# A change to a kernel

A Trainium2 kernel in raw Bass. Each change is traced through the code before it is run; then its result is given, and at the end why.

## The inputs

From the reference program:

~~~python
kernel_name = 'mk_adj_resnorm_d2_adj_r2_97ec63'
~~~

The reference program's inputs, by name, type and shape:

~~~text
x: float32 [4096, 512]
adj: float32 [4096, 4096]
L0_gnn_key: float32 [4096, 512]
L0_gnn_value: float32 [4096, 512]
L0_gnn_Wq: float32 [512, 512]
L0_gnn_bq: float32 [512]
L0_gnn_Wk: float32 [512, 512]
L0_gnn_bk: float32 [512]
L0_gnn_Wv: float32 [512, 512]
L0_gnn_bv: float32 [512]
L0_gnn_Wm: float32 [512, 512]
L0_gnn_bm: float32 [512]
L1_gnn_W: float32 [512, 512]
L1_gnn_b: float32 [512]
~~~

## The kernel

This version passes the check below. Parts that the changes do not touch are left out, as marked.

~~~python
import concourse.bass as bass
from concourse import mybir
from contextlib import ExitStack
fp32 = mybir.dt.float32
f32r = mybir.dt.float32r
fp16 = mybir.dt.float16
bf16 = mybir.dt.bfloat16
ALU = mybir.AluOpType
ACT = mybir.ActivationFunctionType
AX = mybir.AxisListType
HI, LO = 0, 1
PASSES = ((HI, HI), (LO, HI), (HI, LO))
def wait(eng, sem, value):
    if not isinstance(value, int) or value > 0:
        eng.wait_ge(sem, value)
def attention_then_aggregation(nc, x, adj, key, value, wq, bq, wk, bk, wv, bv, wm, bm, w1, b1, out):
    N, D = x.shape
    P = 128
    KD = D // P
    NT = N // P
    HALF = N // 2
    MT = HALF // P
    C = 512
    MC = HALF // C
    TC = C // P
    SCALE = 1.0 / float(N) ** 0.5
    EPS_SCORE = 1e-5
    MASKED = -1e9
    EPS_LN = 1e-5
    ctx = ExitStack()
    def sb(scope, name, shape, dt):
        return scope.enter_context(nc.sbuf_tensor(name, shape, dt))
    def sem(name):
        return ctx.enter_context(nc.semaphore(name))
    t_dram = nc.dram_tensor("t_dram", [NT, P, 2 * D], fp32).ap()
    kt_dram = nc.dram_tensor("kt_dram", [P, 2, KD, HALF], fp32).ap()
    vp_dram = nc.dram_tensor("vp_dram", [P, 2, MT, D], fp32).ap()
    o_dram = nc.dram_tensor("o_dram", [N, D], fp32).ap()
    adj_bf = nc.dram_tensor("adj_bf", [N, N], bf16).ap()
    z_dram = nc.dram_tensor("z_dram", [N, D], fp32).ap()
    with ctx:
        ps = ctx.enter_context(nc.psum_tensor("ps", [P, 8, C], fp32))
        ident = sb(ctx, "ident", [P, P], fp32)
        c_all = sb(ctx, "c_all", [P, NT], fp32)
# ... lines 45 to 49 left out
        KT = sb(resident, "KT", [P, 2, KD, HALF], f32r)
        VP = sb(resident, "VP", [P, 2, MT, D], f32r)
        prep = resident.enter_context(ExitStack())
        Aq = sb(prep, "Aq", [P, 2, KD, D], f32r)
        Wvm = sb(prep, "Wvm", [P, 2, KD, D], f32r)
        bq_k = sb(prep, "bq_k", [P, D], fp32)
        bk_q = sb(prep, "bk_q", [P, D], fp32)
        bqbk = sb(prep, "bqbk", [P, 1], fp32)
        raw = ExitStack()
        wa = sb(raw, "wa", [P, KD, D], fp32)
        wb = sb(raw, "wb", [P, KD, D], fp32)
        wc = sb(raw, "wc", [P, KD, D], fp32)
        wd = sb(raw, "wd", [P, KD, D], fp32)
        bcol = sb(raw, "bcol", [P, 3, KD], fp32)
        brep = sb(raw, "brep", [P, 3, KD, P], fp32)
# ... lines 65 to 70 left out
        s_rmm, s_rout = sem("bias_rows_made"), sem("bias_rows_out")
# ... lines 72 to 74 left out
        with nc.Block() as block:
            @block.gpsimd
            def _(pool):
                nc.gpsimd.memset(ident[:, :], 0.0).then_inc(s_ident, 1)
                nc.gpsimd.memset(ones[:, :], 1.0).then_inc(s_one, 1)
                pool.wait_ge(s_ident, 1)
                nc.gpsimd.affine_select(out=ident[:, :], in_=ident[:, :], compare_op=ALU.not_equal, fill=1.0,
                                        base=0, pattern=[[-1, P]], channel_multiplier=1).then_inc(s_ident, 1)
            @block.sync
            def _(sp):
                for e in range(KD):
                    sp.dma_start(wa[:, e, :], wq[e * P:(e + 1) * P, :]).then_inc(s_w[e], 16)
                    sp.dma_start(wb[:, e, :], wk[e * P:(e + 1) * P, :]).then_inc(s_w[e], 16)
                with nc.allow_non_contiguous_dma(reason="three bias vectors, once"):
                    for n, b in enumerate((bq, bk, bv)):
                        sp.dma_start(bcol[:, n, :], b.rearrange("(k p) -> p k", p=P)).then_inc(s_bc, 16)
                sp.dma_start(bias_o[:, :], bm.rearrange("(a n) -> a n", a=1).to_broadcast([P, D])).then_inc(s_bm, 16)
                sp.dma_start(wc[:, :, :], wv.rearrange("(e p) d -> p e d", p=P)).then_inc(s_wv, 16)
                sp.dma_start(wd[:, :, :], wm.rearrange("(o p) e -> p o e", p=P)).then_inc(s_wm, 16)
            @block.tensor
            def _(pe):
                for e in range(KD):
                    pe.wait_ge(s_w[e], 32)
                    for d in range(KD):
                        last = nc.tensor.matmul(ps[:, d, :], wa[:, e, d * P:(d + 1) * P], wb[:, e, :],
                                                start=(e == 0), stop=(e == KD - 1))
                        if e == KD - 1:
                            last.then_inc(s_amm, 1)
                pe.wait_ge(s_rep, 3)
                for bank, b, w in ((4, 0, wb), (5, 1, wa)):
                    for e in range(KD):
                        last = nc.tensor.matmul(ps[:, bank, :], brep[:, b, e, :], w[:, e, :],
                                                start=(e == 0), stop=(e == KD - 1))
                    last.then_inc(s_rmm, 1)
                for e in range(KD):
                    last = nc.tensor.matmul(ps[:, 6, 0:1], brep[:, 0, e, :], bcol[:, 1, e:e + 1],
                                            start=(e == 0), stop=(e == KD - 1))
                last.then_inc(s_rmm, 1)
                pe.wait_ge(s_wm, 16)
                pe.wait_ge(s_wv, 16)
                pe.wait_ge(s_ident, 2)
                pe.wait_ge(s_alo, KD)
                for e in range(KD):
                    for o in range(KD):
                        last = nc.tensor.transpose(ps[:, e, o * P:(o + 1) * P], wd[:, o, e * P:(e + 1) * P], ident[:, :])
                    last.then_inc(s_wmt, 1)
                pe.wait_ge(s_wmc, KD)
                pe.wait_ge(s_rout, 3)
                for d in range(KD):
                    for e in range(KD):
                        last = nc.tensor.matmul(ps[:, 4 + d, :], wc[:, e, d * P:(d + 1) * P], wb[:, e, :],
                                                start=(e == 0), stop=(e == KD - 1))
                    last.then_inc(s_vmm, 1)
                for e in range(KD):
                    last = nc.tensor.matmul(ps[:, 0, :], brep[:, 2, e, :], wb[:, e, :],
                                            start=(e == 0), stop=(e == KD - 1))
                last.then_inc(s_bmm, 1)
            @block.scalar
            def _(act):
                act.wait_ge(s_bc, 48)
                act.wait_ge(s_one, 1)
                for b in range(3):
                    for e in range(KD):
                        last = nc.scalar.activation(brep[:, b, e, :], ones[:, :], ACT.Copy, scale=bcol[:, b, e:e + 1])
                    last.then_inc(s_rep, 1)
                for d in range(KD):
                    act.wait_ge(s_amm, d + 1)
                    nc.scalar.activation(Aq[:, HI, d, :], ps[:, d, :], ACT.Copy, scale=SCALE).then_inc(s_ahi, 1)
                act.wait_ge(s_rmm, 3)
                for e in range(KD):
                    act.wait_ge(s_wmt, e + 1)
                    nc.scalar.activation(wb[:, e, :], ps[:, e, :], ACT.Copy).then_inc(s_wmc, 1)
                for d in range(KD):
                    act.wait_ge(s_vmm, d + 1)
                    nc.scalar.activation(Wvm[:, HI, d, :], ps[:, 4 + d, :], ACT.Copy).then_inc(s_vhi, 1)
            @block.vector
            def _(dve):
                for d in range(KD):
                    dve.wait_ge(s_ahi, d + 1)
                    nc.vector.scalar_tensor_tensor(out=Aq[:, LO, d, :], in0=ps[:, d, :], scalar=SCALE,
                                                   in1=Aq[:, HI, d, :].bitcast(fp32), op0=ALU.mult,
                                                   op1=ALU.subtract).then_inc(s_alo, 1)
                dve.wait_ge(s_rmm, 3)
                nc.vector.tensor_scalar(bq_k[:, :], ps[:, 4, :], SCALE, None, ALU.mult).then_inc(s_rout, 1)
                nc.vector.tensor_scalar(bk_q[:, :], ps[:, 5, :], SCALE, None, ALU.mult).then_inc(s_rout, 1)
                nc.vector.tensor_scalar(bqbk[:, :], ps[:, 6, 0:1], SCALE, None, ALU.mult).then_inc(s_rout, 1)
                for d in range(KD):
                    dve.wait_ge(s_vhi, d + 1)
                    nc.vector.tensor_tensor(Wvm[:, LO, d, :], ps[:, 4 + d, :], Wvm[:, HI, d, :].bitcast(fp32),
                                            ALU.subtract).then_inc(s_vlo, 1)
                dve.wait_ge(s_bmm, 1)
                dve.wait_ge(s_bm, 16)
                nc.vector.tensor_tensor(bias_o[:, :], ps[:, 0, :], bias_o[:, :], ALU.add).then_inc(s_bout, 1)
        raw.close()
        work = ExitStack()
        rows_a = sb(work, "rows_a", [P, 2, D], fp32)
        rows_b = sb(work, "rows_b", [P, 2, D], fp32)
        srcT = sb(work, "srcT", [P, 2, 2, D], f32r)
        t_full = sb(work, "t_full", [P, 2, D], fp32)
        t_split = sb(work, "t_split", [P, 2, 2 * D], f32r)
        c_tmp = sb(work, "c_tmp", [P, 2], fp32)
        xu = sb(work, "xu", [P, D], fp32)
        a_in = [sem("a_in%d" % b) for b in range(2)]
        b_in = [sem("b_in%d" % b) for b in range(2)]
        k_tr, k_hi, k_lo = sem("k_tr"), sem("k_hi"), sem("k_lo")
        v_tr, vt_hi, vt_lo = sem("v_tr"), sem("vt_hi"), sem("vt_lo")
        v_mm, vp_hi, vp_lo = sem("v_mm"), sem("vp_hi"), sem("vp_lo")
        kt_st, vp_st = sem("kt_st"), sem("vp_st")
        x_tr, xt_hi, xt_lo = sem("x_tr"), sem("xt_hi"), sem("xt_lo")
        c_sum, c_out = sem("c_sum"), sem("c_out")
        t_mm, t_add, t_tr, t_hi, t_lo = [sem(n) for n in ("t_mm", "t_add", "t_tr", "t_hi", "t_lo")]
        t_st = [sem("t_st%d" % b) for b in range(2)]
        BA, BB, BC = 0, 2, 4
        def transposes(bank, source, slot):
            for k in range(KD):
                last = nc.tensor.transpose(ps[:, bank, k * P:(k + 1) * P], source[:, slot, k * P:(k + 1) * P], ident[:, :])
            return last
        def project(bank, slot, w):
            n = 0
            for s, m in PASSES:
                for k in range(KD):
                    last = nc.tensor.matmul(ps[:, bank, :], srcT[:, slot, s, k * P:(k + 1) * P], w[:, m, k, :],
                                            start=(n == 0), stop=(n == 3 * KD - 1))
                    n += 1
            return last
        with nc.Block() as block:
            @block.sync
            def _(sp):
                def kv_loads(i, section):
                    half = (1 - section) * HALF
                    for b in range(2):
                        g = section * MT + 2 * i + b
                        wait(sp, k_tr, g - 1)
                        sp.dma_start(rows_a[:, b, :], key[bass.ds(half + (2 * i + b) * P, P), :]).then_inc(a_in[b], 16)
                        wait(sp, v_tr, g - 1)
                        sp.dma_start(rows_b[:, b, :], value[bass.ds(half + (2 * i + b) * P, P), :]).then_inc(b_in[b], 16)
                def x_loads(i):
                    for b in range(2):
                        g = 2 * i + b
                        wait(sp, x_tr, g - 1)
                        wait(sp, c_sum, g - 1)
                        sp.dma_start(rows_a[:, b, :], x[bass.ds(g * P, P), :]).then_inc(a_in[b], 16)
                kv_loads(0, 0)
                with sp.Fori(1, MT // 2) as i:
                    kv_loads(i, 0)
                sp.wait_ge(k_tr, MT)
                x_loads(0)
                sp.wait_ge(vp_lo, MT)
                with sp.Fori(1, NT // 2) as i:
                    sp.dma_start(vp_dram[:, :, bass.ds(i - 1, 1), :],
                                 VP[:, :, bass.ds(i - 1, 1), :].bitcast(fp32)).then_inc(vp_st, 16)
                    x_loads(i)
                sp.dma_start(vp_dram[:, :, MT - 1, :], VP[:, :, MT - 1, :].bitcast(fp32)).then_inc(vp_st, 16)
                sp.wait_ge(x_tr, NT)
                sp.wait_ge(c_sum, NT)
                kv_loads(0, 1)
                with sp.Fori(1, MT // 2) as i:
                    kv_loads(i, 1)
            @block.tensor
            def _(pe):
                def kv_project(g, b):
                    pe.wait_ge(vt_lo, g + 1)
                    wait(pe, vp_lo, g - 1)
                    project(BC + b, b, Wvm).then_inc(v_mm, 1)
                def kv_step(i, section, first):
                    for b in range(2):
                        g = section * MT + 2 * i + b
                        pe.wait_ge(a_in[b], 16 * (section * (MT // 2 + NT // 2) + i + 1))
                        wait(pe, k_lo, g - 1)
                        transposes(BA + b, rows_a, b).then_inc(k_tr, 1)
                        pe.wait_ge(b_in[b], 16 * (section * MT // 2 + i + 1))
                        wait(pe, vt_lo, g - 1)
                        transposes(BB + b, rows_b, b).then_inc(v_tr, 1)
                        if not (first and b == 0):
                            kv_project(g - 1, 1 - b)
                def kv(section):
                    for i in range(2):
                        kv_step(i, section, i == 0)
                    with pe.Fori(2, MT // 2) as i:
                        kv_step(i, section, False)
                    kv_project((section + 1) * MT - 1, 1)
                def x_step(g, b, i):
                    if i is not None:
                        pe.wait_ge(a_in[b], 16 * (MT // 2 + i + 1))
                        wait(pe, xt_lo, g - 1)
                        transposes(BA + b, rows_a, b).then_inc(x_tr, 1)
                    if not isinstance(g, int) or 1 <= g <= NT:
                        pe.wait_ge(xt_lo, g)
                        wait(pe, t_add, g - 2)
                        project(BC + 1 - b, 1 - b, Aq).then_inc(t_mm, 1)
                    if not isinstance(g, int) or g >= 2:
                        pe.wait_ge(t_add, g - 1)
                        wait(pe, t_lo, g - 3)
                        transposes(BB + b, t_full, b).then_inc(t_tr, 1)
                pe.wait_ge(s_ident, 2)
                kv(0)
                pe.wait_ge(k_lo, MT)
                pe.wait_ge(vp_lo, MT)
                for i in range(2):
                    for b in range(2):
                        x_step(2 * i + b, b, i)
                with pe.Fori(2, NT // 2) as i:
                    for b in range(2):
                        x_step(2 * i + b, b, i)
                for b in range(2):
                    x_step(NT + b, b, None)
                pe.wait_ge(xt_lo, NT)
                pe.wait_ge(t_add, NT)
                pe.wait_ge(t_lo, NT)
                kv(1)
            @block.scalar
            def _(act):
                def kv_value_out(g, tile, b):
                    act.wait_ge(v_mm, g + 1)
                    nc.scalar.activation(VP[:, HI, tile, :], ps[:, BC + b, :], ACT.Copy).then_inc(vp_hi, 1)
                def kv_step(i, section, first):
                    for b in range(2):
                        tile = 2 * i + b
                        g = section * MT + tile
                        act.wait_ge(k_tr, g + 1)
                        nc.scalar.activation(KT[:, HI, :, bass.ts(tile, P)],
                                             ps[:, BA + b, :].rearrange("p (k n) -> p k n", n=P),
                                             ACT.Copy).then_inc(k_hi, 1)
                        act.wait_ge(v_tr, g + 1)
                        wait(act, v_mm, g - 1)
                        nc.scalar.activation(srcT[:, b, HI, :], ps[:, BB + b, :], ACT.Copy).then_inc(vt_hi, 1)
                        if not (first and b == 0):
                            kv_value_out(g - 1, tile - 1, 1 - b)
                def kv(section):
                    for i in range(2):
                        kv_step(i, section, i == 0)
                    with act.Fori(2, MT // 2) as i:
                        kv_step(i, section, False)
                    kv_value_out((section + 1) * MT - 1, MT - 1, 1)
                def x_step(g, b, inside):
                    if inside:
                        act.wait_ge(x_tr, g + 1)
                        wait(act, t_mm, g - 1)
                        nc.scalar.activation(srcT[:, b, HI, :], ps[:, BA + b, :], ACT.Copy).then_inc(xt_hi, 1)
                    if not isinstance(g, int) or g >= 2:
                        act.wait_ge(t_tr, g - 1)
                        return True
                    return False
                kv(0)
                act.wait_ge(v_mm, MT)
                for b in range(2):
                    x_step(b, b, True)
                for b in range(2):
                    x_step(2 + b, b, True)
                    nc.scalar.activation(t_split[:, b, 0:D], ps[:, BB + b, :], ACT.Copy).then_inc(t_hi, 1)
                with act.Fori(2, NT // 2) as i:
                    for b in range(2):
                        x_step(2 * i + b, b, True)
                        act.wait_ge(t_st[b], 16 * (i - 1))
                        nc.scalar.activation(t_split[:, b, 0:D], ps[:, BB + b, :], ACT.Copy).then_inc(t_hi, 1)
                for b in range(2):
                    x_step(NT + b, b, False)
                    act.wait_ge(t_st[b], 16 * (NT // 2 - 1))
                    nc.scalar.activation(t_split[:, b, 0:D], ps[:, BB + b, :], ACT.Copy).then_inc(t_hi, 1)
                act.wait_ge(kt_st, 16 * 2 * KD * MC)
                act.wait_ge(vp_st, 16 * MT)
                kv(1)
            @block.vector
            def _(dve):
                def kv_value_out(g, tile, b):
                    dve.wait_ge(vp_hi, g + 1)
                    nc.vector.tensor_tensor(VP[:, LO, tile, :], ps[:, BC + b, :], VP[:, HI, tile, :].bitcast(fp32),
                                            ALU.subtract).then_inc(vp_lo, 1)
                def kv_step(i, section, first):
                    for b in range(2):
                        tile = 2 * i + b
                        g = section * MT + tile
                        dve.wait_ge(k_hi, g + 1)
                        nc.vector.tensor_tensor(KT[:, LO, :, bass.ts(tile, P)],
                                                ps[:, BA + b, :].rearrange("p (k n) -> p k n", n=P),
                                                KT[:, HI, :, bass.ts(tile, P)].bitcast(fp32),
                                                ALU.subtract).then_inc(k_lo, 1)
                        dve.wait_ge(vt_hi, g + 1)
                        nc.vector.tensor_tensor(srcT[:, b, LO, :], ps[:, BB + b, :], srcT[:, b, HI, :].bitcast(fp32),
                                                ALU.subtract).then_inc(vt_lo, 1)
                        if not (first and b == 0):
                            kv_value_out(g - 1, tile - 1, 1 - b)
                def kv(section):
                    for i in range(2):
                        kv_step(i, section, i == 0)
                    with dve.Fori(2, MT // 2) as i:
                        kv_step(i, section, False)
                    kv_value_out((section + 1) * MT - 1, MT - 1, 1)
                def x_step(g, b, i):
                    if i is not None:
                        dve.wait_ge(xt_hi, g + 1)
                        nc.vector.tensor_tensor(srcT[:, b, LO, :], ps[:, BA + b, :], srcT[:, b, HI, :].bitcast(fp32),
                                                ALU.subtract).then_inc(xt_lo, 1)
                        wait(dve, c_out, g - 1)
                        nc.vector.tensor_tensor_reduce(out=xu[:, :], in0=rows_a[:, b, :], in1=bk_q[:, :], scale=1.0,
                                                       scalar=bqbk[:, 0:1], op0=ALU.mult, op1=ALU.add,
                                                       accum_out=c_tmp[:, b:b + 1]).then_inc(c_sum, 1)
                    if not isinstance(g, int) or 1 <= g <= NT:
                        dve.wait_ge(t_mm, g)
                        wait(dve, t_tr, g - 2)
                        nc.vector.tensor_tensor(t_full[:, 1 - b, :], ps[:, BC + 1 - b, :], bq_k[:, :],
                                                ALU.add).then_inc(t_add, 1)
                    if i is not None:
                        dve.wait_ge(c_sum, g + 1)
                        nc.vector.tensor_copy(c_all[:, bass.ds(g, 1)], c_tmp[:, b:b + 1]).then_inc(c_out, 1)
                    if not isinstance(g, int) or g >= 2:
                        dve.wait_ge(t_hi, g - 1)
                        nc.vector.tensor_tensor(t_split[:, b, D:2 * D], ps[:, BB + b, :],
                                                t_split[:, b, 0:D].bitcast(fp32), ALU.subtract).then_inc(t_lo, 1)
                kv(0)
                for i in range(2):
                    for b in range(2):
                        x_step(2 * i + b, b, i)
                with dve.Fori(2, NT // 2) as i:
                    for b in range(2):
                        x_step(2 * i + b, b, i)
                for b in range(2):
                    x_step(NT + b, b, None)
                kv(1)
            @block.gpsimd
            def _(pool):
                for c in range(MC):
                    pool.wait_ge(k_lo, TC * (c + 1))
                    for s in (HI, LO):
                        for k in range(KD):
                            pool.dma_start(kt_dram[:, s, k, c * C:(c + 1) * C],
                                           KT[:, s, k, c * C:(c + 1) * C].bitcast(fp32)).then_inc(kt_st, 16)
                with pool.Fori(0, NT // 2) as i:
                    for b in range(2):
                        pool.wait_ge(t_lo, 2 * i + b + 1)
                        pool.dma_start(t_dram[2 * i + b, :, :], t_split[:, b, :].bitcast(fp32)).then_inc(t_st[b], 16)
                for b in range(2):
                    pool.wait_ge(t_st[b], 16 * (NT // 2))
        work.close()
        prep.close()
        work = ExitStack()
# ... lines 411 to 445 left out
        BS, BP, BO = 0, 4, 6
        with nc.Block() as block:
            @block.sync
            def _(sp):
                def loads(g, n, b, half):
                    wait(sp, s_mm, MC * (g - 1))
                    sp.dma_start(t_in[:, b, :, :].rearrange("p s d -> p (s d)").bitcast(fp32), t_dram[n, :, :])\
                      .then_inc(q_in[b], 16)
# ... lines 454 to 457 left out
                def loads_x_o(n, b):
                    sp.dma_start(x_in[:, b, :], x[bass.ds(n * P, P), :]).then_inc(xo_in[b], 16)
                    sp.dma_start(o_in[:, b, :], o_dram[bass.ds(n * P, P), :]).then_inc(xo_in[b], 16)
                def store(g, n, b, half):
                    sp.wait_ge(o_out, g + 1)
                    dst = z_dram if half == 1 else o_dram
                    sp.dma_start(dst[bass.ds(n * P, P), :], z_out[:, b, :]).then_inc(o_st[b], 16)
                for n in range(3):
                    loads(n, n, n % 2, 0)
# ... lines 467 to 473 left out
                for c in range(MC):
                    sp.wait_ge(s_mm, MC * (NT - 1) + c + 1)
                    sp.dma_start(KT[:, :, :, c * C:(c + 1) * C].rearrange("p s k n -> p (s k) n").bitcast(fp32),
                                 kt_dram[:, :, :, c * C:(c + 1) * C].rearrange("p s k n -> p (s k) n"))\
# ... lines 478 to 482 left out
                for c in range(MC):
                    if c == 2:
                        loads(NT + 2, 2, 0, 1)
                    sp.dma_start(VP[:, :, c * TC:(c + 1) * TC, :].bitcast(fp32),
                                 vp_dram[:, :, c * TC:(c + 1) * TC, :]).then_inc(vp_in[c], 16)
                store(NT - 1, NT - 1, 1, 0)
                for b in range(2):
# ... lines 490 to 505 left out
            @block.gpsimd
            def _(pool):
                for half in range(2):
                    with pool.Fori(0, NT // 2) as i:
                        for b in range(2):
                            pool.wait_ge(s_adj, MC * (half * NT + 2 * i + b + 1))
                            pool.dma_start(adj_bf[bass.ds((2 * i + b) * P, P), half * HALF:(half + 1) * HALF],
                                           adj_rows[:, b, :]).then_inc(ab_st[b], 16)
                for b in range(2):
                    pool.wait_ge(ab_st[b], 16 * NT)
# ... lines 516 to 762 left out
        work = ExitStack()
        WT = sb(work, "WT", [P, 2, KD, D], f32r)
# ... lines 765 to 770 left out
        QUARTER = N // 4
        QT = QUARTER // P
        adjT = sb(work, "adjT", [P, 4, QT, C], bf16)
        G = sb(work, "G", [P, 2, KD, C], f32r)
# ... lines 775 to 796 left out
        BG, BF = 0, 6
        NB = N // C
        FIRST_F, NEXT_F = 2, 3
        with nc.Block() as block:
            @block.sync
            def _(sp):
                def z_group(i, b):
                    wait(sp, x1_lo, TC * (2 * i + b - 1))
                    sp.dma_start(z_in[:, b, :, :],
                                 z_dram[bass.ds((2 * i + b) * C, C), :].rearrange("(k p) d -> p k d", p=P))\
                      .then_inc(zg_in[b], 16)
                def adj_quarter(nb, q):
                    sp.dma_start_transpose(adjT[:, q, :, :], adj_bf[bass.ds(nb * C, C), q * QUARTER:(q + 1) * QUARTER])\
                      .then_inc(aq_in[q], 16)
                for i in range(NB // 2):
                    for b in range(2):
                        z_group(i, b)
                        if b == 0:
                            adj_quarter(0, i)
                    if i == 0:
                        sp.dma_start(w_raw[:, :, :], w1.rearrange("(o p) e -> p o e", p=P)).then_inc(w_in, 16)
                        sp.dma_start(b1_rep[:, :], b1.rearrange("(a n) -> a n", a=1).to_broadcast([P, D])).then_inc(b1_in, 16)
                with sp.Fori(1, NB) as nb:
                    for q in range(4):
                        if q < 3:
                            sp.wait_ge(a_use, 3 * (nb - 1) + q + 1)
                        else:
                            sp.wait_ge(g_mm, KD * nb)
                        adj_quarter(nb, q)
# ... lines 826 to 991 left out
            def _(pool):
                def z_load(t, b):
                    pool.dma_start(zf[:, b, :], z_dram[bass.ds(t * P, P), :]).then_inc(zf_in[b], 16)
                def store(t, b):
                    pool.wait_ge(f_res, t + 1)
                    pool.dma_start(out[bass.ds(t * P, P), :], res[:, b, :]).then_inc(out_st[b], 16)
                for b in range(2):
                    z_load(b, b)
                with pool.Fori(0, NT // 2 - 1) as i:
                    for b in range(2):
                        store(2 * i + b, b)
                        z_load(2 * i + 2 + b, b)
                for b in range(2):
                    store(NT - 2 + b, b)
                for b in range(2):
                    pool.wait_ge(out_st[b], 16 * (NT // 2))
        work.close()
_INS = ["x", "adj", "L0_gnn_key", "L0_gnn_value", "L0_gnn_Wq", "L0_gnn_bq", "L0_gnn_Wk", "L0_gnn_bk", "L0_gnn_Wv",
        "L0_gnn_bv", "L0_gnn_Wm", "L0_gnn_bm", "L1_gnn_W", "L1_gnn_b"]
def kernel(**inputs):
# ... lines 1012 to 1016 left out
    for name in _INS:
        a = _np.ascontiguousarray(inputs[name])
        arrays["in_" + name] = a
        args.append(nc.dram_tensor("in_" + name, a.shape, mybir.dt.from_np(a.dtype), kind="ExternalInput").ap())
    args.append(nc.dram_tensor("out_0", (4096, 512), fp32, kind="ExternalOutput").ap())
# ... lines 1022 to 1025 left out
~~~

## The check

Each version is built for the chip and then run in the instruction-level simulator with its race detector on. The run must end, and the outputs must be finite and agree with the reference within bounds. A version can fail by a data race, a semaphore race, a deadlock, NaN or inf, wrong values, a read of memory that it has not written, or a refusal by the build. The simulator fills memory that was never written with NaN and refuses most reads of bytes that still belong to an earlier tile. The race detector takes semaphore waits and drains, with what follows from them, as order. Queue order serves between TensorE's matmuls and transposes, except in the row-tile case below; on another engine it does not order a compute instruction's write after an earlier compute instruction's read, whatever the distance. It also counts as data races, when nothing orders them, two engines on one PSUM bank and 32-partition quadrant, reads included; two matmuls from different row tiles of one tiling mode into one bank and quadrant; and two Pool instructions in which different Q7 cores both read or both write the same 16 partitions, the cores being counted from each operand's start partition. A wait on an engine's compute instruction covers its earlier compute instructions. Most reads of SBUF or PSUM bytes last written under another tensor's name are refused, padding included.

## Change 1, to the kernel above

~~~diff
--- before.py
+++ after.py
@@ -52,7 +52,7 @@
         prep = resident.enter_context(ExitStack())
         Aq = sb(prep, "Aq", [P, 2, KD, D], f32r)
         Wvm = sb(prep, "Wvm", [P, 2, KD, D], f32r)
-        bq_k = sb(prep, "bq_k", [P, D], fp32)
+        bq_k = sb(prep, "bq_k", [P, KD], fp32)
         bk_q = sb(prep, "bk_q", [P, D], fp32)
         bqbk = sb(prep, "bqbk", [P, 1], fp32)
         raw = ExitStack()
@@ -101,11 +101,15 @@
                         if e == KD - 1:
                             last.then_inc(s_amm, 1)
                 pe.wait_ge(s_rep, 3)
-                for bank, b, w in ((4, 0, wb), (5, 1, wa)):
+                for d in range(KD):
                     for e in range(KD):
-                        last = nc.tensor.matmul(ps[:, bank, :], brep[:, b, e, :], w[:, e, :],
+                        last = nc.tensor.matmul(ps[:, 4, d:d + 1], wb[:, e, d * P:(d + 1) * P], bcol[:, 0, e:e + 1],
                                                 start=(e == 0), stop=(e == KD - 1))
-                    last.then_inc(s_rmm, 1)
+                last.then_inc(s_rmm, 1)
+                for e in range(KD):
+                    last = nc.tensor.matmul(ps[:, 5, :], brep[:, 1, e, :], wa[:, e, :],
+                                            start=(e == 0), stop=(e == KD - 1))
+                last.then_inc(s_rmm, 1)
                 for e in range(KD):
                     last = nc.tensor.matmul(ps[:, 6, 0:1], brep[:, 0, e, :], bcol[:, 1, e:e + 1],
                                             start=(e == 0), stop=(e == KD - 1))
@@ -155,7 +159,7 @@
                                                    in1=Aq[:, HI, d, :].bitcast(fp32), op0=ALU.mult,
                                                    op1=ALU.subtract).then_inc(s_alo, 1)
                 dve.wait_ge(s_rmm, 3)
-                nc.vector.tensor_scalar(bq_k[:, :], ps[:, 4, :], SCALE, None, ALU.mult).then_inc(s_rout, 1)
+                nc.vector.tensor_scalar(bq_k[:, :], ps[:, 4, 0:KD], SCALE, None, ALU.mult).then_inc(s_rout, 1)
                 nc.vector.tensor_scalar(bk_q[:, :], ps[:, 5, :], SCALE, None, ALU.mult).then_inc(s_rout, 1)
                 nc.vector.tensor_scalar(bqbk[:, :], ps[:, 6, 0:1], SCALE, None, ALU.mult).then_inc(s_rout, 1)
                 for d in range(KD):
@@ -169,37 +173,46 @@
         work = ExitStack()
         rows_a = sb(work, "rows_a", [P, 2, D], fp32)
         rows_b = sb(work, "rows_b", [P, 2, D], fp32)
-        srcT = sb(work, "srcT", [P, 2, 2, D], f32r)
-        t_full = sb(work, "t_full", [P, 2, D], fp32)
-        t_split = sb(work, "t_split", [P, 2, 2 * D], f32r)
+        valueT = sb(work, "valueT", [P, 2, 2, D], f32r)
         c_tmp = sb(work, "c_tmp", [P, 2], fp32)
         xu = sb(work, "xu", [P, D], fp32)
         a_in = [sem("a_in%d" % b) for b in range(2)]
         b_in = [sem("b_in%d" % b) for b in range(2)]
+        x_tr, xt_hi, xt_lo = sem("x_tr"), sem("xt_hi"), sem("xt_lo")
+        c_sum, c_out = sem("c_sum"), sem("c_out")
+        t_mm, t_hi, t_lo = sem("t_mm"), sem("t_hi"), sem("t_lo")
+        t_st = [sem("t_st%d" % b) for b in range(2)]
         k_tr, k_hi, k_lo = sem("k_tr"), sem("k_hi"), sem("k_lo")
         v_tr, vt_hi, vt_lo = sem("v_tr"), sem("vt_hi"), sem("vt_lo")
         v_mm, vp_hi, vp_lo = sem("v_mm"), sem("vp_hi"), sem("vp_lo")
         kt_st, vp_st = sem("kt_st"), sem("vp_st")
-        x_tr, xt_hi, xt_lo = sem("x_tr"), sem("xt_hi"), sem("xt_lo")
-        c_sum, c_out = sem("c_sum"), sem("c_out")
-        t_mm, t_add, t_tr, t_hi, t_lo = [sem(n) for n in ("t_mm", "t_add", "t_tr", "t_hi", "t_lo")]
-        t_st = [sem("t_st%d" % b) for b in range(2)]
         BA, BB, BC = 0, 2, 4
+        NG = N // C
+        def xT(slot, s):
+            return VP[:, s, slot * KD:(slot + 1) * KD, :]
+        def queries(slot, s):
+            return VP[:, s, 2 * KD + slot * TC:2 * KD + (slot + 1) * TC, :]
         def transposes(bank, source, slot):
             for k in range(KD):
                 last = nc.tensor.transpose(ps[:, bank, k * P:(k + 1) * P], source[:, slot, k * P:(k + 1) * P], ident[:, :])
             return last
-        def project(bank, slot, w):
-            n = 0
-            for s, m in PASSES:
-                for k in range(KD):
-                    last = nc.tensor.matmul(ps[:, bank, :], srcT[:, slot, s, k * P:(k + 1) * P], w[:, m, k, :],
-                                            start=(n == 0), stop=(n == 3 * KD - 1))
-                    n += 1
-            return last
+        def group_loop(eng, group):
+            for b in range(2):
+                group(b, b, True)
+            with eng.Fori(1, NG // 2 - 1) as i:
+                for b in range(2):
+                    group(2 * i + b, b, True)
+            for b in range(2):
+                group(NG - 2 + b, b, b == 0)
         with nc.Block() as block:
             @block.sync
             def _(sp):
+                def x_loads(i):
+                    for b in range(2):
+                        n = 2 * i + b
+                        wait(sp, x_tr, n - 1)
+                        wait(sp, c_sum, n - 1)
+                        sp.dma_start(rows_a[:, b, :], x[bass.ds(n * P, P), :]).then_inc(a_in[b], 16)
                 def kv_loads(i, section):
                     half = (1 - section) * HALF
                     for b in range(2):
@@ -208,88 +221,99 @@
                         sp.dma_start(rows_a[:, b, :], key[bass.ds(half + (2 * i + b) * P, P), :]).then_inc(a_in[b], 16)
                         wait(sp, v_tr, g - 1)
                         sp.dma_start(rows_b[:, b, :], value[bass.ds(half + (2 * i + b) * P, P), :]).then_inc(b_in[b], 16)
-                def x_loads(i):
-                    for b in range(2):
-                        g = 2 * i + b
-                        wait(sp, x_tr, g - 1)
-                        wait(sp, c_sum, g - 1)
-                        sp.dma_start(rows_a[:, b, :], x[bass.ds(g * P, P), :]).then_inc(a_in[b], 16)
-                kv_loads(0, 0)
-                with sp.Fori(1, MT // 2) as i:
-                    kv_loads(i, 0)
-                sp.wait_ge(k_tr, MT)
                 x_loads(0)
-                sp.wait_ge(vp_lo, MT)
                 with sp.Fori(1, NT // 2) as i:
-                    sp.dma_start(vp_dram[:, :, bass.ds(i - 1, 1), :],
-                                 VP[:, :, bass.ds(i - 1, 1), :].bitcast(fp32)).then_inc(vp_st, 16)
                     x_loads(i)
-                sp.dma_start(vp_dram[:, :, MT - 1, :], VP[:, :, MT - 1, :].bitcast(fp32)).then_inc(vp_st, 16)
                 sp.wait_ge(x_tr, NT)
                 sp.wait_ge(c_sum, NT)
-                kv_loads(0, 1)
-                with sp.Fori(1, MT // 2) as i:
-                    kv_loads(i, 1)
+                for section in range(2):
+                    kv_loads(0, section)
+                    with sp.Fori(1, MT // 2) as i:
+                        kv_loads(i, section)
             @block.tensor
             def _(pe):
-                def kv_project(g, b):
+                def x_turn(G, j):
+                    n = TC * G + j
+                    pe.wait_ge(a_in[j % 2], 8 * (TC * G + j - j % 2 + 2))
+                    wait(pe, xt_lo, n - 1)
+                    transposes(BA + j % 2, rows_a, j % 2).then_inc(x_tr, 1)
+                def query_features(G, b, e):
+                    pe.wait_ge(xt_lo, TC * (G + 1))
+                    wait(pe, t_lo, KD * (G - 1) + e + 1)
+                    n = 0
+                    for s, m in PASSES:
+                        for k in range(KD):
+                            last = nc.tensor.matmul(ps[:, BC + e, :], Aq[:, m, k, e * P:(e + 1) * P], xT(b, s)[:, k, :],
+                                                    start=(n == 0), stop=(n == 3 * KD - 1))
+                            n += 1
+                    last.then_inc(t_mm, 1)
+                def group(G, b, turn_next):
+                    for e in range(KD):
+                        if turn_next:
+                            x_turn(G + 1, e)
+                        query_features(G, b, e)
+                def value_project(g, b):
                     pe.wait_ge(vt_lo, g + 1)
                     wait(pe, vp_lo, g - 1)
-                    project(BC + b, b, Wvm).then_inc(v_mm, 1)
-                def kv_step(i, section, first):
-                    for b in range(2):
-                        g = section * MT + 2 * i + b
-                        pe.wait_ge(a_in[b], 16 * (section * (MT // 2 + NT // 2) + i + 1))
+                    n = 0
+                    for s, m in PASSES:
+                        for k in range(KD):
+                            last = nc.tensor.matmul(ps[:, BC + b, :], valueT[:, b, s, k * P:(k + 1) * P], Wvm[:, m, k, :],
+                                                    start=(n == 0), stop=(n == 3 * KD - 1))
+                            n += 1
+                    last.then_inc(v_mm, 1)
+                def kv_chunk(section, c):
+                    for j in range(TC):
+                        b = j % 2
+                        g = section * MT + TC * c + j
+                        pair = section * MT // 2 + TC // 2 * c + j // 2 + 1
+                        pe.wait_ge(a_in[b], 16 * (NT // 2 + pair))
                         wait(pe, k_lo, g - 1)
                         transposes(BA + b, rows_a, b).then_inc(k_tr, 1)
-                        pe.wait_ge(b_in[b], 16 * (section * MT // 2 + i + 1))
+                        pe.wait_ge(b_in[b], 16 * pair)
                         wait(pe, vt_lo, g - 1)
                         transposes(BB + b, rows_b, b).then_inc(v_tr, 1)
-                        if not (first and b == 0):
-                            kv_project(g - 1, 1 - b)
-                def kv(section):
-                    for i in range(2):
-                        kv_step(i, section, i == 0)
-                    with pe.Fori(2, MT // 2) as i:
-                        kv_step(i, section, False)
-                    kv_project((section + 1) * MT - 1, 1)
-                def x_step(g, b, i):
-                    if i is not None:
-                        pe.wait_ge(a_in[b], 16 * (MT // 2 + i + 1))
-                        wait(pe, xt_lo, g - 1)
-                        transposes(BA + b, rows_a, b).then_inc(x_tr, 1)
-                    if not isinstance(g, int) or 1 <= g <= NT:
-                        pe.wait_ge(xt_lo, g)
-                        wait(pe, t_add, g - 2)
-                        project(BC + 1 - b, 1 - b, Aq).then_inc(t_mm, 1)
-                    if not isinstance(g, int) or g >= 2:
-                        pe.wait_ge(t_add, g - 1)
-                        wait(pe, t_lo, g - 3)
-                        transposes(BB + b, t_full, b).then_inc(t_tr, 1)
+                        if not (isinstance(g, int) and g == 0):
+                            value_project(g - 1, 1 - b)
                 pe.wait_ge(s_ident, 2)
-                kv(0)
-                pe.wait_ge(k_lo, MT)
-                pe.wait_ge(vp_lo, MT)
-                for i in range(2):
-                    for b in range(2):
-                        x_step(2 * i + b, b, i)
-                with pe.Fori(2, NT // 2) as i:
-                    for b in range(2):
-                        x_step(2 * i + b, b, i)
-                for b in range(2):
-                    x_step(NT + b, b, None)
+                for j in range(TC):
+                    x_turn(0, j)
+                group_loop(pe, group)
                 pe.wait_ge(xt_lo, NT)
-                pe.wait_ge(t_add, NT)
-                pe.wait_ge(t_lo, NT)
-                kv(1)
+                pe.wait_ge(t_lo, KD * NG - 2)
+                for section in range(2):
+                    kv_chunk(section, 0)
+                    with pe.Fori(1, MC) as c:
+                        kv_chunk(section, c)
+                value_project(NT - 1, 1)
             @block.scalar
             def _(act):
-                def kv_value_out(g, tile, b):
+                def x_out(G, b, j):
+                    act.wait_ge(x_tr, TC * G + j + 1)
+                    wait(act, t_mm, KD * (G - 1))
+                    nc.scalar.activation(xT(b, HI)[:, :, j * P:(j + 1) * P],
+                                         ps[:, BA + j % 2, :].rearrange("p (k n) -> p k n", n=P),
+                                         ACT.Copy).then_inc(xt_hi, 1)
+                def group(G, b, turn_next):
+                    for e in range(KD):
+                        if turn_next:
+                            x_out(G + 1, 1 - b, e)
+                        act.wait_ge(t_mm, KD * G + e + 1)
+                        if not isinstance(G, int) or G >= 2:
+                            act.wait_ge(t_st[b], 16 * (G - b))
+                        nc.scalar.activation(queries(b, HI)[:, :, e * P:(e + 1) * P],
+                                             ps[:, BC + e, :].rearrange("p (j n) -> p j n", n=P),
+                                             ACT.Identity, bias=bq_k[:, e:e + 1]).then_inc(t_hi, 1)
+                def value_out(g, tile, b):
                     act.wait_ge(v_mm, g + 1)
                     nc.scalar.activation(VP[:, HI, tile, :], ps[:, BC + b, :], ACT.Copy).then_inc(vp_hi, 1)
-                def kv_step(i, section, first):
-                    for b in range(2):
-                        tile = 2 * i + b
+                def kv_chunk(section, c):
+                    if section == 1:
+                        act.wait_ge(kt_st, 16 * 2 * KD * (c + 1))
+                        act.wait_ge(vp_st, 16 * (c + 1))
+                    for j in range(TC):
+                        b = j % 2
+                        tile = TC * c + j
                         g = section * MT + tile
                         act.wait_ge(k_tr, g + 1)
                         nc.scalar.activation(KT[:, HI, :, bass.ts(tile, P)],
@@ -297,52 +321,58 @@
                                              ACT.Copy).then_inc(k_hi, 1)
                         act.wait_ge(v_tr, g + 1)
                         wait(act, v_mm, g - 1)
-                        nc.scalar.activation(srcT[:, b, HI, :], ps[:, BB + b, :], ACT.Copy).then_inc(vt_hi, 1)
-                        if not (first and b == 0):
-                            kv_value_out(g - 1, tile - 1, 1 - b)
-                def kv(section):
-                    for i in range(2):
-                        kv_step(i, section, i == 0)
-                    with act.Fori(2, MT // 2) as i:
-                        kv_step(i, section, False)
-                    kv_value_out((section + 1) * MT - 1, MT - 1, 1)
-                def x_step(g, b, inside):
-                    if inside:
-                        act.wait_ge(x_tr, g + 1)
-                        wait(act, t_mm, g - 1)
-                        nc.scalar.activation(srcT[:, b, HI, :], ps[:, BA + b, :], ACT.Copy).then_inc(xt_hi, 1)
-                    if not isinstance(g, int) or g >= 2:
-                        act.wait_ge(t_tr, g - 1)
-                        return True
-                    return False
-                kv(0)
-                act.wait_ge(v_mm, MT)
-                for b in range(2):
-                    x_step(b, b, True)
-                for b in range(2):
-                    x_step(2 + b, b, True)
-                    nc.scalar.activation(t_split[:, b, 0:D], ps[:, BB + b, :], ACT.Copy).then_inc(t_hi, 1)
-                with act.Fori(2, NT // 2) as i:
-                    for b in range(2):
-                        x_step(2 * i + b, b, True)
-                        act.wait_ge(t_st[b], 16 * (i - 1))
-                        nc.scalar.activation(t_split[:, b, 0:D], ps[:, BB + b, :], ACT.Copy).then_inc(t_hi, 1)
-                for b in range(2):
-                    x_step(NT + b, b, False)
-                    act.wait_ge(t_st[b], 16 * (NT // 2 - 1))
-                    nc.scalar.activation(t_split[:, b, 0:D], ps[:, BB + b, :], ACT.Copy).then_inc(t_hi, 1)
-                act.wait_ge(kt_st, 16 * 2 * KD * MC)
-                act.wait_ge(vp_st, 16 * MT)
-                kv(1)
+                        nc.scalar.activation(valueT[:, b, HI, :], ps[:, BB + b, :], ACT.Copy).then_inc(vt_hi, 1)
+                        if not isinstance(tile, int) or tile > 0:
+                            value_out(g - 1, tile - 1, 1 - b)
+                        elif section == 1:
+                            value_out(g - 1, MT - 1, 1 - b)
+                for j in range(TC):
+                    x_out(0, 0, j)
+                group_loop(act, group)
+                for section in range(2):
+                    kv_chunk(section, 0)
+                    if section == 0:
+                        for b in range(2):
+                            act.wait_ge(t_st[b], 16 * NG)
+                    with act.Fori(1, MC) as c:
+                        kv_chunk(section, c)
+                value_out(NT - 1, MT - 1, 1)
             @block.vector
             def _(dve):
-                def kv_value_out(g, tile, b):
+                def x_out(G, b, j):
+                    n = TC * G + j
+                    dve.wait_ge(xt_hi, n + 1)
+                    nc.vector.tensor_tensor(xT(b, LO)[:, :, j * P:(j + 1) * P],
+                                            ps[:, BA + j % 2, :].rearrange("p (k n) -> p k n", n=P),
+                                            xT(b, HI)[:, :, j * P:(j + 1) * P].bitcast(fp32),
+                                            ALU.subtract).then_inc(xt_lo, 1)
+                    wait(dve, c_out, n - 1)
+                    nc.vector.tensor_tensor_reduce(out=xu[:, :], in0=rows_a[:, j % 2, :], in1=bk_q[:, :], scale=1.0,
+                                                   scalar=bqbk[:, 0:1], op0=ALU.mult, op1=ALU.add,
+                                                   accum_out=c_tmp[:, j % 2:j % 2 + 1]).then_inc(c_sum, 1)
+                def c_keep(n, b):
+                    dve.wait_ge(c_sum, n + 1)
+                    nc.vector.tensor_copy(c_all[:, bass.ds(n, 1)], c_tmp[:, b:b + 1]).then_inc(c_out, 1)
+                def group(G, b, turn_next):
+                    for e in range(KD):
+                        if turn_next:
+                            x_out(G + 1, 1 - b, e)
+                        dve.wait_ge(t_hi, KD * G + e + 1)
+                        nc.vector.scalar_tensor_tensor(out=queries(b, LO)[:, :, e * P:(e + 1) * P],
+                                                       in0=ps[:, BC + e, :].rearrange("p (j n) -> p j n", n=P),
+                                                       scalar=bq_k[:, e:e + 1],
+                                                       in1=queries(b, HI)[:, :, e * P:(e + 1) * P].bitcast(fp32),
+                                                       op0=ALU.add, op1=ALU.subtract).then_inc(t_lo, 1)
+                        if turn_next:
+                            c_keep(TC * (G + 1) + e, e % 2)
+                def value_out(g, tile, b):
                     dve.wait_ge(vp_hi, g + 1)
                     nc.vector.tensor_tensor(VP[:, LO, tile, :], ps[:, BC + b, :], VP[:, HI, tile, :].bitcast(fp32),
                                             ALU.subtract).then_inc(vp_lo, 1)
-                def kv_step(i, section, first):
-                    for b in range(2):
-                        tile = 2 * i + b
+                def kv_chunk(section, c):
+                    for j in range(TC):
+                        b = j % 2
+                        tile = TC * c + j
                         g = section * MT + tile
                         dve.wait_ge(k_hi, g + 1)
                         nc.vector.tensor_tensor(KT[:, LO, :, bass.ts(tile, P)],
@@ -350,61 +380,41 @@
                                                 KT[:, HI, :, bass.ts(tile, P)].bitcast(fp32),
                                                 ALU.subtract).then_inc(k_lo, 1)
                         dve.wait_ge(vt_hi, g + 1)
-                        nc.vector.tensor_tensor(srcT[:, b, LO, :], ps[:, BB + b, :], srcT[:, b, HI, :].bitcast(fp32),
+                        nc.vector.tensor_tensor(valueT[:, b, LO, :], ps[:, BB + b, :], valueT[:, b, HI, :].bitcast(fp32),
                                                 ALU.subtract).then_inc(vt_lo, 1)
-                        if not (first and b == 0):
-                            kv_value_out(g - 1, tile - 1, 1 - b)
-                def kv(section):
-                    for i in range(2):
-                        kv_step(i, section, i == 0)
-                    with dve.Fori(2, MT // 2) as i:
-                        kv_step(i, section, False)
-                    kv_value_out((section + 1) * MT - 1, MT - 1, 1)
-                def x_step(g, b, i):
-                    if i is not None:
-                        dve.wait_ge(xt_hi, g + 1)
-                        nc.vector.tensor_tensor(srcT[:, b, LO, :], ps[:, BA + b, :], srcT[:, b, HI, :].bitcast(fp32),
-                                                ALU.subtract).then_inc(xt_lo, 1)
-                        wait(dve, c_out, g - 1)
-                        nc.vector.tensor_tensor_reduce(out=xu[:, :], in0=rows_a[:, b, :], in1=bk_q[:, :], scale=1.0,
-                                                       scalar=bqbk[:, 0:1], op0=ALU.mult, op1=ALU.add,
-                                                       accum_out=c_tmp[:, b:b + 1]).then_inc(c_sum, 1)
-                    if not isinstance(g, int) or 1 <= g <= NT:
-                        dve.wait_ge(t_mm, g)
-                        wait(dve, t_tr, g - 2)
-                        nc.vector.tensor_tensor(t_full[:, 1 - b, :], ps[:, BC + 1 - b, :], bq_k[:, :],
-                                                ALU.add).then_inc(t_add, 1)
-                    if i is not None:
-                        dve.wait_ge(c_sum, g + 1)
-                        nc.vector.tensor_copy(c_all[:, bass.ds(g, 1)], c_tmp[:, b:b + 1]).then_inc(c_out, 1)
-                    if not isinstance(g, int) or g >= 2:
-                        dve.wait_ge(t_hi, g - 1)
-                        nc.vector.tensor_tensor(t_split[:, b, D:2 * D], ps[:, BB + b, :],
-                                                t_split[:, b, 0:D].bitcast(fp32), ALU.subtract).then_inc(t_lo, 1)
-                kv(0)
-                for i in range(2):
-                    for b in range(2):
-                        x_step(2 * i + b, b, i)
-                with dve.Fori(2, NT // 2) as i:
-                    for b in range(2):
-                        x_step(2 * i + b, b, i)
-                for b in range(2):
-                    x_step(NT + b, b, None)
-                kv(1)
+                        if not isinstance(tile, int) or tile > 0:
+                            value_out(g - 1, tile - 1, 1 - b)
+                        elif section == 1:
+                            value_out(g - 1, MT - 1, 1 - b)
+                for j in range(TC):
+                    x_out(0, 0, j)
+                    c_keep(j, j % 2)
+                group_loop(dve, group)
+                for section in range(2):
+                    kv_chunk(section, 0)
+                    with dve.Fori(1, MC) as c:
+                        kv_chunk(section, c)
+                value_out(NT - 1, MT - 1, 1)
             @block.gpsimd
             def _(pool):
+                with pool.Fori(0, NG // 2) as i:
+                    for b in range(2):
+                        G = 2 * i + b
+                        pool.wait_ge(t_lo, KD * (G + 1))
+                        for s in (HI, LO):
+                            pool.dma_start(t_dram[bass.ds(TC * G, TC), :, s * D:(s + 1) * D].rearrange("j p d -> p j d"),
+                                           queries(b, s).bitcast(fp32)).then_inc(t_st[b], 16)
                 for c in range(MC):
                     pool.wait_ge(k_lo, TC * (c + 1))
                     for s in (HI, LO):
                         for k in range(KD):
                             pool.dma_start(kt_dram[:, s, k, c * C:(c + 1) * C],
                                            KT[:, s, k, c * C:(c + 1) * C].bitcast(fp32)).then_inc(kt_st, 16)
-                with pool.Fori(0, NT // 2) as i:
-                    for b in range(2):
-                        pool.wait_ge(t_lo, 2 * i + b + 1)
-                        pool.dma_start(t_dram[2 * i + b, :, :], t_split[:, b, :].bitcast(fp32)).then_inc(t_st[b], 16)
-                for b in range(2):
-                    pool.wait_ge(t_st[b], 16 * (NT // 2))
+                    pool.wait_ge(vp_lo, TC * (c + 1))
+                    pool.dma_start(vp_dram[:, :, c * TC:(c + 1) * TC, :],
+                                   VP[:, :, c * TC:(c + 1) * TC, :].bitcast(fp32)).then_inc(vp_st, 16)
+                pool.wait_ge(kt_st, 16 * 2 * KD * MC)
+                pool.wait_ge(vp_st, 16 * MC)
         work.close()
         prep.close()
         work = ExitStack()
~~~

### Trace

1. The diff, in order.
 - `bq_k` shrinks from [P, D] to [P, KD].
 - The tensor block fills bank 4 with four one-column groups; bank 5 is unrolled.
 - The vector engine evacuates `ps[:, 4, 0:KD]`.
 - `srcT`, `t_full` and `t_split` go; `valueT` comes. `xT` and `queries` are views into `VP`.
 - Semaphores `t_add` and `t_tr` go. `group_loop` is new.
 - x now runs before both key/value sections, with new loops on sync, tensor, scalar and vector.
 - Scalar section 1 waits on `kt_st` and `vp_st` by chunk instead of on their totals.
 - Pool stores query groups, then KT chunks, and takes the VP stores from sync.

2. Sizes. The output is (4096, 512), so KD=4, NT=32, HALF=2048, MT=16, C=512, MC=4, TC=4, NG=8. `xT` slots occupy VP tiles 0-3 and 4-7, and `queries` slots tiles 8-11 and 12-15. All 16 tiles are used and none overlap. `valueT` is as large as `srcT`, while two buffers vanish, so space shrinks.

3. Bank 4. For each d, `wb[:, e, d * P:(d + 1) * P]` is stationary and `bcol[:, 0, e:e + 1]` moves. Output partition p gets the sum of Wk[row, d*128+p]·bq[row], the old value with feature on partitions. Does the next group's start disturb column d? The Trainium skill's PSUM page says the start clears bits over the bank but leaves the data, and group d is already finished. `bcol` is ready because `s_rep` 3 follows the scalar wait `s_bc` 48. Three increments of `s_rmm` remain, so the vector wait closes it.

4. x loads and turns. Sync loads tile n after `x_tr` and `c_sum` reach n-1, so slot n%2 has lost both readers of tile n-2. The tensor wait is `8 * (TC * G + j - j % 2 + 2)`: G=0 gives 16, 16, 32, 32; G=7 gives 240, 240, 256, 256. With 16 loads per slot the last is 256. Bank 0 or 1 is reused after `xt_lo` n-1, which covers tile n-2.

5. Query groups. `query_features` waits `xt_lo` 4(G+1), then `t_lo` 4(G-1)+e+1. For G=0 these latter values are -3 to 0, so no wait; for G=1, e=0 it is 1, the vector read of bank 4; for G=7, e=3 it is 28. The product has Aq stationary, so partitions are features and columns are queries: `queries[p, j, e*128+n]`. The store puts that in `t_dram[4G+j, p, s*D + e*128+n]`, the old layout. Scalar Identity adds the per-partition bias and vector computes sum plus bias minus HI, so the split agrees.

6. Does `xT` get overwritten early? `x_out(G+1)` waits `t_mm` 4G, the end of group G-1 that used the slot. The vector LO write follows `xt_hi`. Closed. Each `c_keep` waits `c_sum` for its own reduction before the next reduction, so `xu` writes are ordered; `c_tmp` reuse waits `c_out` n-1.

7. Query stores. Each group adds two DMAs, 32 in all, to `t_st[b]`. Group G waits `16 * (G - b)`: G=2 gives 32, G=5 gives 64, G=7 gives 96. Can later increments satisfy it? No: the store of group G needs its `t_lo`, which needs this wait first. At each wait the value equals everything issued. `group_loop` covers 0,1, then 2-5, then 6,7.

8. Handover to key/value. Tensor waits `t_lo` 30, which is group 7, e=1, so banks 4 and 5 are read out; banks 6 and 7 are not used again here. Scalar has already waited `t_mm` 32, so VP tiles 0-7 are free. Chunk 0 writes only tiles 0-2 before `act.wait_ge(t_st[b], 16 * NG)`, 128 per slot, the full total, which frees tiles 8-15. Sync waits `x_tr` and `c_sum` 32 before key rows.

9. Key/value counts. Section 0, c=0, j=0 has pair 1, so `a_in` is 272 and `b_in` 16. Section 0, c=2, j=3 has pair 6: 352 and 96. Section 1, c=3, j=3 has pair 16: 512 and 256. Both end at totals. Value 15 is projected in section 1, j=0, and both evacuators follow with `MT - 1`. Value 31 is last. No cycle: VP chunk 3 needs `vp_lo` 16, available from section 1, j=0, while scalar's first wait there needs only chunk 0.

10. What do the section 1 waits establish? The lines are `act.wait_ge(kt_st, 16 * 2 * KD * (c + 1))` and `act.wait_ge(vp_st, 16 * (c + 1))`, so c=0 waits for 128 and 16. Pool issues for each c eight KT DMAs and one VP DMA, all increasing the same two semaphores. Between chunks it waits only `k_lo` and `vp_lo`, never a store's completion.

11. By hand: after section 0 the vector engine has `k_lo` 16 and `vp_lo` 15 within reach. Pool can pass chunk 0 (`k_lo` 4, `vp_lo` 4), chunk 1 (8, 8), chunk 2 (12, 12), and issue chunk 3's KT stores. That is up to 32 KT DMAs, 512 counts, and three VP DMAs, 48 counts, outstanding together. Scalar's wait for 128 can then be met by a mixture from chunks 0 to 3, and the wait for 16 by VP chunk 1 or by partial completions.

12. Does Pool queue order rescue it? The Trainium skill's DMA page says that SDMA engines finish independently, that nothing orders DMAs across the 16 engines, and that two in-flight DMAs sharing a semaphore let a later one fill the earlier one's count. So no order is available. Nor does another wait help: sync, tensor and vector never wait on these two semaphores, and Pool's waits on totals stand at its end.

13. The consequence: after c=0, scalar writes KT HI tile 16-16=0 and vector LO tile 0, while a chunk 0 store may still read them; VP tile 0 follows at j=1. The old waits, 512 for `kt_st` and 16·MT for `vp_st`, demanded all increments and were unambiguous. For c=3 the new values 512 and 64 are totals, but c=0, 1 and 2 are not.

14. Weighing. Layout, counts, operands and progress close. The fault is the threshold shared by concurrent stores. It is a wait that different DMAs' increments can meet, encountered at the wait itself, before the resulting unordered overwrite of KT. The forecast is therefore a semaphore race at the section 1 wait on `kt_st`, with a data race on KT as the second label.

Verdict before the run: it fails with a semaphore race (chance of passing: 14 in 100).

### Result

The version failed with a semaphore race.

~~~text
SemaphoreRace: Activation (I-1693) waits for semaphore $146 kt_st >= 128, which can be met by Pool (I-2485) (incremented it to 16), Pool (I-2486) (incremented it to 32), Pool (I-2487) (incremented it to 48), Pool (I-2488) (incremented it to 64), Pool (I-2489) (incremented it to 80), Pool (I-2490) (incremented it to 96), Pool (I-2491) (incremented it to 112), Pool (I-2492) (incremented it to 128) and also by Pool (I-2511) (incremented it to 336), Pool (I-2512) (incremented it to 352), Pool (I-2513) (incremented it to 368), Pool (I-2514) (incremented it to 384), Pool (I-2518) (incremented it to 400), Pool (I-2519) (incremented it to 416), Pool (I-2520) (incremented it to 432), Pool (I-2521) (incremented it to 448): on hardware the wait may pass after either.
~~~

## Trying a fix

Steps 10 to 13 found this. Activation I-1693 waits for chunk 0's eight KT stores, I-2485 to I-2492; I-2511 to I-2514 (336 to 384) belong to chunk 2, I-2518 to I-2521 (400 to 448) to chunk 3. Pool must complete `kt_st` and `vp_st` per chunk.

~~~diff
--- before.py
+++ after.py
@@ -414,6 +414,6 @@
                     pool.dma_start(vp_dram[:, :, c * TC:(c + 1) * TC, :],
                                    VP[:, :, c * TC:(c + 1) * TC, :].bitcast(fp32)).then_inc(vp_st, 16)
-                pool.wait_ge(kt_st, 16 * 2 * KD * MC)
-                pool.wait_ge(vp_st, 16 * MC)
+                    pool.wait_ge(kt_st, 16 * 2 * KD * (c + 1))
+                    pool.wait_ge(vp_st, 16 * (c + 1))
         work.close()
         prep.close()
~~~

Pool now issues chunk c+1 only after `kt_st` and `vp_st` hold all of chunk c, so later increments follow those that scalar counts. The last turn still waits for 512 and 64. No cycle appears: `vp_lo` 16 needs only chunk 0's stores, which Pool has finished before it reaches chunk 3. The remaining risk is a fault elsewhere in the reordered sections, hidden until now; counts and layout otherwise close by hand. Chance of passing: 86 in 100.

The patched version passed the check.

The run confirms that holding Pool back after each chunk removes the race on `kt_st`; nothing was run on a chip. The patch cures the fault and keeps the waits by chunk. It gives up overlap between one chunk's stores and the next's. The `vp_st` line was not tested alone. "Pool must complete `kt_st` and `vp_st` per chunk" is too strong: a semaphore for each chunk, with scalar's chunk loop unrolled, would also serve.

## Why change 1 failed

An increment that a wait did not count is safe if it is ordered after the wait, or after the increments that the wait counted; here it was neither. The Trainium skill's DMA page agrees: DMAs in flight on one semaphore can fill each other's counts. The kernel before the change was protected by full totals, which every store had to supply. On a chip, scalar could overwrite KT columns that chunk 0's store still reads (not run).

The trace in hindsight. The deciding steps that hold are 10 to 12. Recounted: 32 KT stores give 512, the `c` = 0 waits are 128 and 16, and `vp_lo` 15 is enough for three VP stores before section 1.

The result settles the `kt_st` wait. The message does not name `vp_st`; the same arithmetic makes it likely. The overwrite of KT and VP in step 13 was not reported separately; the patched version lacks it, since its scalar waits now imply that the stores of that chunk have completed. The passing run also leaves the bank 4 groups, the query layout and the handover of steps 3 to 9 without a fault under the check.

To carry over. When a wait for the total of a DMA semaphore is replaced by partial thresholds per chunk, check that the issuer holds back the next chunk's DMAs until the earlier ones have completed or until the partial wait has passed, or that each chunk in flight has its own semaphore.
